# A change to a kernel

A Trainium2 kernel in raw Bass. Each change is traced through the code before it is run; then its result is given, and at the end why.

## The inputs

From the reference program:

~~~python
kernel_name = 'mk_decoder_postln_d4_seqx_r8_6d6d22'
~~~

The reference program's inputs, by name, type and shape:

~~~text
x: float32 [4, 512, 128]
ctx_1024: float32 [4, 154, 128]
mask_BxS2_if1: int32 [4, 154]
mask_BxSxS2_ik0: int32 [4, 512, 154]
mask_BxS2_bk0: bool [4, 154]
L0_attn_Wq: float32 [128, 128]
L0_attn_Wk: float32 [128, 128]
L0_attn_Wv: float32 [128, 128]
L0_xattn_w_q: float32 [128, 128]
L0_xattn_w_k: float32 [128, 128]
L0_xattn_w_v: float32 [128, 128]
L0_xattn_w_o: float32 [128, 128]
L0_ffn_gate_weight: float32 [16, 128]
L0_ffn_e_bias: float32 [16]
L0_ffn_gate_proj: float32 [16, 64, 128]
L0_ffn_up_proj: float32 [16, 64, 128]
L0_ffn_down_proj: float32 [16, 128, 64]
L1_attn_q_proj_weight: float32 [128, 128]
L1_attn_k_proj_weight: float32 [128, 128]
L1_attn_v_proj_weight: float32 [128, 128]
L1_attn_o_proj_weight: float32 [128, 128]
L1_xattn_Wq: float32 [128, 128]
L1_xattn_Wkv: float32 [16, 128]
L1_xattn_Wc: float32 [128, 128]
L1_ffn_ln_g: float32 [128]
L1_ffn_ln_b: float32 [128]
L1_ffn_attn_w: float32 [128, 128]
L1_ffn_attn_b: float32 [128]
L1_ffn_gate_w: float32 [128, 8]
L1_ffn_w1: float32 [8, 128, 512]
L1_ffn_b1: float32 [8, 512]
L1_ffn_w2: float32 [8, 512, 128]
L1_ffn_b2: float32 [8, 128]
L1_ffn_next_w: float32 [128, 128]
L1_ffn_next_b: float32 [128]
L2_attn_wq1: float32 [16, 128, 8]
L2_attn_wk1: float32 [16, 128, 8]
L2_attn_wq2: float32 [16, 128, 8]
L2_attn_wk2: float32 [16, 128, 8]
L2_attn_wv: float32 [16, 128, 8]
L2_attn_ln_gamma: float32 [128]
L2_attn_ln_beta: float32 [128]
L2_attn_lamb: float32 []
L2_xattn_W_kv: float32 [128, 256]
L2_xattn_b_kv: float32 [256]
L2_xattn_W_q: float32 [128, 128]
L2_xattn_b_q: float32 [128]
L2_xattn_W_o: float32 [128, 128]
L2_xattn_b_o: float32 [128]
L2_ffn_gate_w: float32 [128, 64]
L2_ffn_shared_gate_w: float32 [128, 1]
L2_ffn_shared_gate_up_w: float32 [128, 512]
L2_ffn_shared_down_w: float32 [256, 128]
L2_ffn_expert_gate_up_w: float32 [64, 128, 128]
L2_ffn_expert_down_w: float32 [64, 64, 128]
L3_attn_Wqkv: float32 [384, 128]
L3_attn_bqkv: float32 [384]
L3_attn_Wproj: float32 [128, 128]
L3_attn_bproj: float32 [128]
L3_attn_scale: float32 []
L3_xattn_ln_x_g: float32 [128]
L3_xattn_ln_x_b: float32 [128]
L3_xattn_ln_l_g: float32 [128]
L3_xattn_ln_l_b: float32 [128]
L3_xattn_q_gamma: float32 [64]
L3_xattn_k_gamma: float32 [64]
L3_xattn_W_q: float32 [128, 128]
L3_xattn_W_kv: float32 [128, 256]
L3_xattn_W_out: float32 [128, 128]
L3_xattn_b_out: float32 [128]
L3_ffn_Wqkv: float32 [6, 128, 3072]
L3_ffn_q_scale: float32 [6, 64]
L3_ffn_k_scale: float32 [6, 64]
L3_ffn_Wo: float32 [6, 1024, 128]
L3_ffn_ln_g: float32 [6, 128]
L3_ffn_ln_b: float32 [6, 128]
L3_ffn_W1: float32 [6, 128, 682]
L3_ffn_b1: float32 [6, 682]
L3_ffn_W2: float32 [6, 341, 128]
L3_ffn_b2: float32 [6, 128]
~~~

## The kernel

This version passes the check below. Parts that the changes do not touch are left out, as marked.

~~~python
from contextlib import ExitStack
import concourse.bass as bass
from concourse import mybir
F32 = mybir.dt.float32
BF16 = mybir.dt.bfloat16
I32 = mybir.dt.int32
U32 = mybir.dt.uint32
ALU = mybir.AluOpType
ACT = mybir.ActivationFunctionType
AX = mybir.AxisListType
P = 128
B, S, D = 4, 512, 128
CTX = 154
T = B * S
QT = S // P
NT = T // P
# ... lines 17 to 28 left out
def ds(start, size):
    return bass.ds(start, size)
_USED = {}
def room(nc, stack):
    def sbuf(name, shape, dtype=F32):
        _USED[name] = n = _USED.get(name, 0) + 1
        return stack.enter_context(nc.sbuf_tensor(f"{name}_{n}", shape, dtype))
    return sbuf
def signals(nc, stack, *names):
    handles = {}
    for name in (*names, "held"):
        _USED[name] = n = _USED.get(name, 0) + 1
        handles[name] = stack.enter_context(nc.semaphore(f"{name}_{n}"))
    return handles
# ... lines 43 to 48 left out
def hold(engine, s, sem, value):
    engine.wait_ge(sem, value)
    engine.sem_inc(s["held"], 1)
class Chain:
    def __init__(self, engine, sem, before=0):
        self.engine, self.sem, self.before, self.n = engine, sem, before, 0
    def step(self, instruction):
        self.n += 1
        instruction.then_inc(self.sem, 1)
        self.engine.wait_ge(self.sem, self.before + self.n)
class Chip:
    pass
def open_chip(nc, stack):
    g = Chip()
    sbuf = room(nc, stack)
    g.x = sbuf("x_tokens", [P, NT, D])
    g.xT = sbuf("x_transposed", [P, T])
# ... lines 66 to 83 left out
    g.banks = stack.enter_context(nc.psum_tensor("banks", [P, 8, S], F32))
    g.bank = [g.banks[:, i, :] for i in range(8)]
    return g
def load_chip(nc, g, io):
    with ExitStack() as stack:
        s = signals(nc, stack, "loaded", "cast_done", "filled", "cleared", "patterns_done", "columns_ready",
                    "columns_stored")
        with nc.Block() as block:
            @block.tensor
            def _(pe):
                pe.wait_ge(g.cast_loaded, 112)
                pe.wait_ge(s["filled"], 1)
# ... lines 96 to 100 left out
            def _(sp):
                sp.dma_start(g.x[:, :, :], io["x"].rearrange("b (t p) d -> p (b t) d", p=P)).then_inc(s["loaded"], 16)
                sp.dma_start(g.xT[:, :], io["xT"]).then_inc(s["loaded"], 16)
# ... lines 104 to 115 left out
            def _(dve):
                nc.vector.memset(g.ones_bf[:, :], 1.0).then_inc(s["filled"], 1)
                nc.vector.memset(g.power[:, :], -0.5).then_inc(s["filled"], 1)
                nc.vector.memset(g.zero[:, :], 0.0).then_inc(s["filled"], 1)
                nc.vector.memset(g.ones[:, :], 1.0).then_inc(s["filled"], 1)
# ... lines 121 to 128 left out
            def _(act):
                act.wait_ge(s["filled"], 4)
                nc.scalar.activation(g.warm[:, :], g.zero[:, :], ACT.Exp).then_inc(s["filled"], 1)
        clear(nc, s)
def finish(nc, g, source, y, w_out=None, bias_row=None):
    with ExitStack() as stack:
        sbuf = room(nc, stack)
        yT = sbuf("fin_yT", [P, 2, S])
# ... lines 137 to 147 left out
        with nc.Block() as block:
# ... lines 149 to 208 left out
            def _(act):
# ... lines 210 to 219 left out
                if source == "heads":
                    for b in range(B):
# ... lines 222 to 224 left out
                        nc.scalar.activation(yT[:, b % 2, :], g.bank[b % 2][:, :], ACT.Copy).then_inc(s["yT_evacuated"], 1)
# ... lines 226 to 247 left out
    def __init__(self, w, context, parts, bias=None):
        self.w, self.context, self.parts, self.bias = w, context, parts, bias
# ... lines 250 to 254 left out
        sbuf = room(nc, stack)
        nk = CTX if values.context else S
        whole = g.ctxT if values.context else g.xT
# ... lines 258 to 338 left out
def attend(nc, g, q_parts, k_parts, rows, out, context, causal=False, key_bias=None, mask=None):
# ... lines 340 to 343 left out
    C = n_kt
# ... lines 345 to 349 left out
    RING = 4
    QUAD = PAIRS // 2
    with ExitStack() as stack:
        sbuf = room(nc, stack)
# ... lines 354 to 374 left out
        def after(engine, name, count):
            if not isinstance(count, int) or count > 0:
                engine.wait_ge(s[name], count)
        def pairs_of(slot, engine):
            slot(0, 0, 0)
            with engine.Fori(0, B - 1) as b:
                for a in range(1, PAIRS):
                    slot(b * PAIRS + a, b, a)
                slot(b * PAIRS + PAIRS, b + 1, 0)
            for a in range(1, PAIRS):
                slot((B - 1) * PAIRS + a, B - 1, a)
# ... lines 386 to 453 left out
        def pe_turned(pe, n, ring, k):
# ... lines 455 to 458 left out
            for e in range(2):
# ... lines 460 to 462 left out
                nc.tensor.matmul(t_bank[e][:, q0:S], k_stack[ring][rows_e, k0:k0 + P], q_stack[ring][rows_e, q0:S],
                                 start=plain, stop=True, skip_group_check=True).then_inc(s["turned_ready"], 1)
# ... lines 465 to 528 left out
        def pool_rows(pool, b, a, u, quad):
            hold(pool, s, s["values_done"], quad * C + C)
            nc.gpsimd.tensor_copy(pair_rows[u][:, :, :, 0:DH + 1],
                                  tile_rows[:, ds(b * n_kt, n_kt), ds(a * 2, 2), :]).then_inc(s["rows_copied"], 1)
# ... lines 533 to 544 left out
        with nc.Block() as block:
# ... lines 546 to 557 left out
            def _(pe):
# ... lines 559 to 581 left out
                pe.sem_inc(s["max_turned"], 2)
                pe.sem_inc(s["values_done"], C)
                pe.sem_inc(s["heads_ready"], 1)
                pe.wait_ge(s["filled"], fills)
# ... lines 586 to 604 left out
            def _(act):
# ... lines 606 to 619 left out
                act.sem_inc(s["exp_done"], 4)
                act.sem_inc(s["headsT_copied"], 1)
# ... lines 622 to 627 left out
            def _(pool):
                pool.wait_ge(s["filled"], fills)
# ... lines 630 to 640 left out
            def _(dve):
# ... lines 642 to 651 left out
                dve.sem_inc(s["max_done"], 4)
                dve.sem_inc(s["out_done"], 1)
                for buffer in cleared:
                    nc.vector.memset(buffer[:, :], 0.0).then_inc(s["filled"], 1)
                for buffer in pair_rows:
                    nc.vector.memset(buffer[:, :, :, :], 0.0).then_inc(s["filled"], 1)
                dve.wait_ge(s["filled"], fills)
# ... lines 659 to 668 left out
def load(nc, g, copies, ones=(), zeros=()):
    with ExitStack() as stack:
        s = signals(nc, stack, "loaded", "filled")
        with nc.Block() as block:
# ... lines 673 to 678 left out
            def _(dve):
                for buffers, value in ((ones, 1.0), (zeros, 0.0)):
                    for dst in buffers:
                        nc.vector.memset(dst, value).then_inc(s["filled"], 1)
# ... lines 683 to 687 left out
        sbuf = room(nc, stack)
# ... lines 689 to 712 left out
        sbuf = room(nc, stack)
# ... lines 714 to 725 left out
        sbuf = room(nc, stack)
# ... lines 727 to 754 left out
def count_best_rows(nc, g, w_q, iota, ones_column, key_bias, taken):
    with ExitStack() as stack:
        sbuf = room(nc, stack)
# ... lines 758 to 764 left out
        with nc.Block() as block:
            @block.tensor
            def _(pe):
                with pe.Fori(0, B) as b:
# ... lines 769 to 771 left out
                    for t in range(QT):
                        nc.tensor.matmul(g.bank[1 + t][:, 0:CTX], qT[:, t * P:(t + 1) * P],
                                         g.ctxT[:, ds(b * CTX, CTX)], start=True, stop=True).then_inc(s["scores_ready"], 1)
# ... lines 775 to 812 left out
def differential_attention_2(nc, g, io):
    with ExitStack() as stack:
        sbuf = room(nc, stack)
        w = {n: sbuf(f"w_{n}", [P, D]) for n in ("q1", "k1", "q2", "k2", "v")}
        parts = {n: sbuf(f"{n}_parts", [P, 3, T], BF16) for n in ("q1", "k1", "q2", "k2")}
# ... lines 818 to 828 left out
def differ(nc, g, out, gamma, beta, lamb):
    with ExitStack() as stack:
        sbuf = room(nc, stack)
# ... lines 832 to 837 left out
        with nc.Block() as block:
            @block.gpsimd
            def _(pool):
                with pool.Fori(0, B) as b:
# ... lines 842 to 846 left out
            def _(dve):
# ... lines 848 to 853 left out
                with dve.Fori(0, B) as b:
                    here = ds(b * QT, QT)
# ... lines 856 to 877 left out
def context_attention_2(nc, g, io):
    with ExitStack() as stack:
        sbuf = room(nc, stack)
# ... lines 881 to 894 left out
        with ExitStack() as inner:
            s = signals(nc, inner, "masked")
# ... lines 897 to 907 left out
def spread_experts(nc, g, combine, n_experts, parts):
    with ExitStack() as stack:
        sbuf = room(nc, stack)
        split = sbuf("split", [P, 3, NT, n_experts], BF16)
        left = sbuf("split_left", [P, NT, n_experts])
        s = signals(nc, stack, "split_done", "turned", "stored")
        with nc.Block() as block:
# ... lines 915 to 922 left out
            def _(pe):
                pe.wait_ge(s["split_done"], 4)
                for n in range(3 * B):
# ... lines 926 to 928 left out
                    for t in range(QT):
                        ins = nc.tensor.matmul(g.bank[n % 4][0:n_experts, t * P:(t + 1) * P],
# ... lines 931 to 934 left out
            def _(act):
                for n in range(3 * B):
                    j, b = n % 3, n // 3
                    act.wait_ge(s["turned"], n + 1)
                    nc.scalar.activation(parts[0:n_experts, j, b * S:(b + 1) * S], g.bank[n % 4][0:n_experts, :],
                                         ACT.Copy).then_inc(s["stored"], 1)
        clear(nc, s)
def router_logits(nc, g, w, n_out, logits):
    with ExitStack() as stack:
        s = signals(nc, stack, "ready", "stored")
        with nc.Block() as block:
            @block.tensor
            def _(pe):
                for t in range(NT):
                    ins = nc.tensor.matmul(g.bank[t // QT][:, (t % QT) * P:(t % QT) * P + n_out],
                                           g.xT[:, t * P:(t + 1) * P], w[:, 0:n_out], start=True, stop=True)
# ... lines 951 to 959 left out
def choose_top(nc, step, choice, n_experts, k, top, buf):
    v = choice[:, :, 0:n_experts]
    def wide(x):
        return x.unsqueeze(2).to_broadcast([P, NT, n_experts])
    for t in range(NT):
        step(nc.vector.max(top[:, t, :], choice[:, t, 0:n_experts]))
    least = wide(top[:, :, k - 1])
    step(nc.vector.tensor_tensor(buf.above[:, :, :], v, least, ALU.is_gt))
    step(nc.vector.tensor_tensor(buf.equal[:, :, :], v, least, ALU.is_equal))
    step(nc.vector.tensor_reduce(buf.count[:, :], buf.above[:, :, :], AX.X, ALU.add))
    step(nc.vector.tensor_scalar(buf.count[:, :], buf.count[:, :], -1.0, float(k), ALU.mult, ALU.add))
    step(nc.vector.tensor_tensor_scan(buf.order[:, :, :].rearrange("p t e -> p (t e)"),
                                      buf.goes_on[:, :, :].rearrange("p t e -> p (t e)"),
                                      buf.equal[:, :, :].rearrange("p t e -> p (t e)"), 0.0, ALU.mult, ALU.add))
    step(nc.vector.tensor_tensor(buf.order[:, :, :], buf.order[:, :, :], wide(buf.count[:, :]), ALU.is_le))
    step(nc.vector.tensor_tensor(buf.order[:, :, :], buf.order[:, :, :], buf.equal[:, :, :], ALU.mult))
    step(nc.vector.tensor_tensor(buf.chosen[:, :, :], buf.order[:, :, :], buf.above[:, :, :], ALU.add))
class TopBuffers:
    def __init__(self, sbuf, n_experts):
        self.above = sbuf("top_above", [P, NT, n_experts])
        self.equal = sbuf("top_equal", [P, NT, n_experts])
        self.order = sbuf("top_order", [P, NT, n_experts])
        self.chosen = sbuf("top_chosen", [P, NT, n_experts])
        self.goes_on = sbuf("top_goes_on", [P, NT, n_experts])
# ... lines 984 to 1066 stand in the diff
            @block.vector
            def _(dve):
# ... lines 1069 to 1083 stand in the diff
def grouped_experts_0(nc, g, io):
    E, G, K = 16, 4, 4
    with ExitStack() as stack:
        sbuf = room(nc, stack)
        yT = sbuf("yT", [P, T])
        parts = sbuf("combine_parts", [E, 3, T], BF16)
        select = sbuf("expert_select", [E, E // 2 * P], BF16)
        with ExitStack() as inner:
            sbuf = room(nc, inner)
            w, bias, choose_f = sbuf("router_w", [P, E]), sbuf("router_bias", [P, E]), sbuf("select_f", [E, E // 2 * P])
            logits, scores = sbuf("router_logits", [P, NT, E]), sbuf("router_scores", [P, NT, E])
            choice = sbuf("router_choice", [P, NT, E])
            pair, best2 = sbuf("pair_sum", [P, NT, G]), sbuf("best_two", [P, NT, G])
            wins, rank = sbuf("group_wins", [P, NT]), sbuf("group_rank", [P, NT, G])
            top = sbuf("top8", [P, NT, 8])
            total = sbuf("total", [P, NT])
            buf = TopBuffers(sbuf, E)
            load(nc, g, [(w[:, :], io["L0_ffn_gate_weight"]), (bias[:, :], io["L0_ffn_e_bias"]),
                         (choose_f[:, :], io["c_select16"]), (buf.goes_on[:, :, :], io["c_goes_on16"])])
            router_logits(nc, g, w, E, logits)
            s = signals(nc, inner, "exp_done", "routed")
            with nc.Block() as block:
# ... lines 1106 to 1109 left out
                def _(dve):
                    step = Chain(dve, s["routed"]).step
                    tt, ts = nc.vector.tensor_tensor, nc.vector.tensor_scalar
                    step(nc.vector.tensor_copy(select[:, :], choose_f[:, :]))
# ... lines 1114 to 1137 left out
                    step(nc.vector.tensor_reduce(total[:, :], scores[:, :, :], AX.X, ALU.add))
                    step(ts(total[:, :], total[:, :], 1e-20, None, ALU.add))
                    step(nc.vector.reciprocal(total[:, :], total[:, :]))
                    step(tt(scores[:, :, :], scores[:, :, :], total[:, :].unsqueeze(2).to_broadcast([P, NT, E]), ALU.mult))
            clear(nc, s)
            spread_experts(nc, g, scores, E, parts)
        experts(nc, g, io["L0_ffn_pairs"], E // 2, E, parts, select, yT)
        finish(nc, g, "transposed", yT)
def limited_experts_2(nc, g, io):
    E, K, CAPACITY = 64, 8, 64
    C = E + 1
    n_pairs = E // 2 + 2
    with ExitStack() as stack:
        sbuf = room(nc, stack)
        yT = sbuf("yT", [P, T])
        parts = sbuf("combine_parts", [C, 3, T], BF16)
        select = sbuf("expert_select", [C, n_pairs * P], BF16)
        with ExitStack() as inner:
            sbuf = room(nc, inner)
            w, choose_f = sbuf("router_w", [P, C]), sbuf("select_f", [C, n_pairs * P])
            logits, combine = sbuf("router_logits", [P, NT, C]), sbuf("combine", [P, NT, C])
            probs = sbuf("router_probs", [P, NT, E])
            most, total = sbuf("router_most", [P, NT]), sbuf("total", [P, NT])
# ... lines 1161 to 1170 left out
            s = signals(nc, inner, "shifted", "exp_done", "routed", "chosen_done", "counted")
            with nc.Block() as block:
# ... lines 1173 to 1178 left out
                def _(pe):
                    pe.wait_ge(s["chosen_done"], 1)
                    for t in range(NT):
                        dst = g.bank[t // 8][:, (t % 8) * E:(t % 8 + 1) * E]
                        nc.tensor.matmul(dst, before[:, :], chosen[:, t, :], start=True, stop=False,
                                         skip_group_check=True)
                        ins = nc.tensor.matmul(dst, all_ones[:, :], running[:, t, :], start=False, stop=True,
                                               skip_group_check=True)
                    ins.then_inc(s["counted"], 1)
                @block.vector
                def _(dve):
# ... lines 1190 to 1193 left out
                    step(nc.vector.tensor_copy(select[:, :], choose_f[:, :]))
# ... lines 1195 to 1200 left out
                    step(nc.vector.tensor_reduce(total[:, :], probs[:, :, :], AX.X, ALU.add))
                    step(nc.vector.reciprocal(total[:, :], total[:, :]))
                    step(tt(probs[:, :, :], probs[:, :, :], wide(total[:, :]), ALU.mult))
# ... lines 1204 to 1208 left out
                    dve.sem_inc(s["chosen_done"], 1)
                    step(tt(probs[:, :, :], probs[:, :, :], buf.chosen[:, :, :], ALU.mult))
                    step(nc.vector.tensor_reduce(total[:, :], probs[:, :, :], AX.X, ALU.add))
                    step(nc.vector.reciprocal(total[:, :], total[:, :]))
                    step(tt(probs[:, :, :], probs[:, :, :], wide(total[:, :]), ALU.mult))
# ... lines 1214 to 1221 left out
            spread_experts(nc, g, combine, C, parts)
        experts(nc, g, io["L2_ffn_pairs"], n_pairs, C, parts, select, yT)
        finish(nc, g, "transposed", yT)
def fixed_experts_1(nc, g, io):
    E, F = 8, 4
    PACK = 2 * F * P + F + 1
    with ExitStack() as stack:
        sbuf = room(nc, stack)
# ... lines 1230 to 1234 left out
        with ExitStack() as inner:
# ... lines 1236 to 1243 left out
            with nc.Block() as block:
# ... lines 1245 to 1256 left out
                def _(dve):
                    with dve.Fori(0, B // 2) as i:
                        for u in range(2):
                            b = i * 2 + u
                            nc.vector.tensor_copy(z[:, u], g.x[:, ds(b * QT, QT), :]).then_inc(s["z_done"], 1)
# ... lines 1262 to 1307 left out
        with ExitStack() as inner:
            sbuf = room(nc, inner)
            w = [sbuf(f"fixed_w{u}", [P, PACK]) for u in range(2)]
            hidden = [sbuf(f"fixed_h{u}", [P, F, 2 * P]) for u in range(2)]
# ... lines 1312 to 1315 left out
            w_loaded = (s["w_loaded0"], s["w_loaded1"])
            x_view = xaT[:, :].rearrange("p (m n) -> p m n", m=2)
            o_view = outT[:, :].rearrange("p (m n) -> p m n", m=2)
            with nc.Block() as block:
                @block.sync
                def _(sp):
                    with sp.Fori(0, E // 2) as i:
                        for u in range(2):
                            sp.wait_ge(s["y_done"], i * 2 + u + 1)
                            sp.dma_start(w[u][:, :], io["L1_ffn_experts"][ds(i * 2 + u, 1), :, :].rearrange(
                                "e p n -> p (e n)")).then_inc(w_loaded[u], 16)
                @block.tensor
                def _(pe):
                    with pe.Fori(0, E // 2) as i:
                        for u in range(2):
                            e = i * 2 + u
                            pe.wait_ge(w_loaded[u], i * 16 + 16)
# ... lines 1333 to 1347 left out
                        for u in range(2):
                            e = i * 2 + u
                            pe.wait_ge(s["y_done"], e + 3)
# ... lines 1351 to 1354 left out
                def _(act):
                    act.sem_inc(s["h_done"], 8)
                    act.sem_inc(s["y_done"], 2)
                    nc.scalar.activation(scrap[:, :], g.zero[:, :], ACT.Gelu).then_inc(s["warmed"], 1)
                    with act.Fori(0, E // 2) as i:
# ... lines 1360 to 1367 left out
                        for u in range(2):
                            e = i * 2 + u
                            act.wait_ge(s["y_ready"], e + 1)
                            nc.scalar.activation(y[u][:, :], g.bank[4 + u][:, 0:256], ACT.Identity,
                                                 bias=w[u][:, PACK - 1:PACK]).then_inc(s["y_done"], 1)
# ... lines 1373 to 1378 left out
                    act.wait_ge(s["warmed"], 1)
                    nc.scalar.activation(scrap[:, :], g.zero[:, :], ACT.Exp).then_inc(s["warmed"], 1)
            clear(nc, s)
        finish(nc, g, "transposed", outT)
def linear_attention_3(nc, g, io):
    SMALL = 1e-3
    with ExitStack() as stack:
        sbuf = room(nc, stack)
# ... lines 1387 to 1402 left out
        with nc.Block() as block:
            @block.tensor
            def _(pe):
                with pe.Fori(0, B) as b:
# ... lines 1407 to 1413 left out
                    pe.wait_ge(s["y_done"], b * 2 + 2)
# ... lines 1415 to 1417 left out
            def _(act):
                act.sem_inc(s["out_done"], 1)
# ... lines 1420 to 1427 left out
            def _(dve):
                dve.sem_inc(s["lin_done"], 3)
                with dve.Fori(0, B) as b:
# ... lines 1431 to 1453 left out
                    nc.vector.tensor_tensor(kv[:, :], feat[0][:, :], kv_sum[:, :], ALU.mult).then_inc(s["y_done"], 1)
                    dve.wait_ge(s["y_done"], b * 2 + 1)
                    nc.vector.tensor_tensor(y[:, :], kv[:, :], above[:, :], ALU.mult).then_inc(s["y_done"], 1)
        clear(nc, s)
        finish(nc, g, "transposed", outT)
def sparse_or_soft_attention_0(nc, g, io):
    with ExitStack() as stack:
        sbuf = room(nc, stack)
# ... lines 1462 to 1465 left out
        with ExitStack() as inner:
# ... lines 1467 to 1469 left out
            with nc.Block() as block:
                @block.vector
                def _(dve):
# ... lines 1473 to 1475 left out
                    dve.wait_ge(s["total"], 1)
# ... lines 1477 to 1480 left out
                def _(pe):
                    pe.wait_ge(s["summed"], 2)
                    nc.tensor.matmul(g.bank[0][:, 0:1], all_ones[:, :], absolute[:, :], start=True,
                                     stop=True).then_inc(s["total"], 1)
# ... lines 1485 to 1502 left out
def sorted_attention(nc, g, w, flag, no_flag, y):
    steps = list(sorting_steps())
    with ExitStack() as stack:
        sbuf = room(nc, stack)
# ... lines 1507 to 1521 left out
        with nc.Block() as block:
            @block.gpsimd
            def _(pool):
                with pool.Fori(0, B // 2) as i:
                    for u in range(2):
                        nc.gpsimd.tensor_copy(src[u][:, :], g.xT[:, ds((i * 2 + u) * S, S)]).then_inc(s["src_copied"], 1)
# ... lines 1528 to 1575 left out
            def _(act):
# ... lines 1577 to 1608 left out
                act.sem_inc(s["qk_copied"], 1)
                act.sem_inc(s["v_copied"], 1)
                act.sem_inc(s["scores_copied"], 2)
                act.sem_inc(s["turned_copied"], 2)
                act.sem_inc(s["y_copied"], 1)
                act.sem_inc(s["y_ready"], 2)
# ... lines 1615 to 1621 left out
            def _(dve):
                def sort(b, u, step, chain):
                    src_buf, dst = scores[u], buf_a
                    for size, mirrored in steps:
                        half = size // 2
# ... lines 1627 to 1633 left out
                        nc.vector.tensor_tensor(o[:, :, 0:half], low, high_back, ALU.max).then_inc(s["chain"], 1)
                        nc.vector.tensor_tensor(o[:, :, half:size], low_back, high, ALU.min).then_inc(s["chain"], 1)
# ... lines 1636 to 1639 left out
                nc.vector.memset(ones[:, :], 1.0).then_inc(s["filled"], 1)
                dve.wait_ge(s["filled"], 1)
                dve.sem_inc(s["soft_scaled"], 1)
                dve.sem_inc(s["turned"], 1)
# ... lines 1644 to 1683 left out
def latent_attention_3(nc, g, io):
    HEADS, WIDE = 2, 64
# ... lines 1686 to 1689 left out
        sbuf = room(nc, stack)
# ... lines 1691 to 1700 left out
def latent_projections(nc, g, io, qT, kT, v, bias_columns, bias_rows, w_out, b_out):
    HEADS, WIDE = 2, 64
# ... lines 1703 to 1705 left out
        sbuf = room(nc, stack)
# ... lines 1707 to 1924 left out
def latent_heads(nc, g, qT, kT, v, bias_columns, bias_rows, headsT):
    HEADS, WIDE = 2, 64
    TILES = QT + 2
    RING = 4
    LAST = TILES - 1
    narrow = CTX - P
    with ExitStack() as stack:
        sbuf = room(nc, stack)
# ... lines 1933 to 1948 left out
        def half(e):
# ... lines 1950 to 1952 left out
        with nc.Block() as block:
            @block.tensor
            def _(pe):
# ... lines 1956 to 1978 left out
                def turned(b, k):
# ... lines 1980 to 1987 left out
                    for e in range(HEADS):
                        nc.tensor.matmul(g.bank[4 + e][:, :], kT[b][half(e), k * P:(k + 1) * P], qT[b][half(e), :],
                                         start=False, stop=True, skip_group_check=True).then_inc(s["turned_ready"], 1)
# ... lines 1991 to 2008 left out
                pe.wait_ge(s["filled"], fills)
# ... lines 2010 to 2027 left out
            def _(act):
# ... lines 2029 to 2053 left out
                act.wait_ge(s["filled"], fills)
# ... lines 2055 to 2064 left out
            def _(pool):
                def add(b, k):
# ... lines 2067 to 2069 left out
                    for e in range(HEADS):
                        total = totals[b % 2][e]
# ... lines 2072 to 2076 left out
                def split(b):
# ... lines 2078 to 2080 left out
                    parts = max_parts[:, :, :, :].rearrange("p q e i -> p e q i")
                    nc.gpsimd.tensor_copy(parts[:, :, :, 0], minus_max[:, :, :]).then_inc(s["first_done"], 1)
                    pool.wait_ge(s["first_done"], b + 1)
                    nc.gpsimd.tensor_tensor(left[:, :, :], minus_max[:, :, :], parts[:, :, :, 0], ALU.subtract).then_inc(s["left_done"], 1)
                    pool.wait_ge(s["left_done"], b + 1)
                    nc.gpsimd.tensor_copy(parts[:, :, :, 1], left[:, :, :]).then_inc(s["second_done"], 1)
                    pool.wait_ge(s["second_done"], b + 1)
                    nc.gpsimd.tensor_tensor(parts[:, :, :, 2], left[:, :, :], parts[:, :, :, 1], ALU.subtract).then_inc(s["third_done"], 1)
                pool.wait_ge(s["filled"], fills)
# ... lines 2090 to 2096 left out
            def _(dve):
# ... lines 2098 to 2113 left out
                nc.vector.memset(ones[:, :], 1.0).then_inc(s["filled"], 1)
                nc.vector.memset(ones_bf[:, :], 1.0).then_inc(s["filled"], 1)
                nc.vector.memset(max_parts[:, :, :, :], 0.0).then_inc(s["filled"], 1)
                for e in range(HEADS):
                    nc.vector.memset(last_probs[e][:, :], 0.0).then_inc(s["filled"], 1)
# ... lines 2119 to 2128 left out
def local_attention_layers_3(nc, g, io):
    LAYERS, HEADS, WIDE = 6, 16, 64
    HP = HEADS * WIDE // P
# ... lines 2132 to 2137 left out
    half = WIDE // 2
# ... lines 2139 to 2145 left out
    with ExitStack() as stack:
        sbuf = room(nc, stack)
        yT = sbuf("loc_yT", [P, T])
# ... lines 2149 to 2200 left out
        def when(engine, name, count):
            if not isinstance(count, int) or count > 0:
                engine.wait_ge(s[name], count)
# ... lines 2204 to 2212 left out
        with nc.Block() as block:
            @block.sync
            def _(sp):
# ... lines 2216 to 2224 left out
                def whole_layer(layer, following, u):
# ... lines 2226 to 2229 left out
                    sp.dma_start(w_o[:, :], io["L3_ffn_Wo"][ds(layer, 1)]).then_inc(s["o_loaded"], 16)
# ... lines 2231 to 2233 left out
                    sp.dma_start(pack[:, :], io["L3_ffn_pack"][ds(layer, 1)]).then_inc(s["pack_loaded"], 16)
# ... lines 2235 to 2315 left out
            def _(pe):
# ... lines 2317 to 2346 left out
                def turned(n, u):
                    when(pe, "heads_done", n)
                    pe.wait_ge(s["rows_copied"], n + 1)
                    for h in range(2):
                        nc.tensor.matmul(g.bank[4 + h][:, 0:SPAN], adder_of[h][:, :], adder[:, :],
                                         start=True, stop=False, skip_group_check=True)
                    for j in (*range(NB), -1):
                        for r in range(2):
                            for i, cols, qs in blocks(r):
# ... lines 2356 to 2358 left out
                                for h in range(2):
                                    rows = slice(h * WIDE, (h + 1) * WIDE)
                                    ins = nc.tensor.matmul(g.bank[4 + h][r * BLOCK:(r + 1) * BLOCK, cols],
                                                           kT[u][rows, key:key + BLOCK],
                                                           qT[u][rows, r * HALF + qs.start:r * HALF + qs.stop],
                                                           start=False, stop=(j == -1), skip_group_check=True)
                    ins.then_inc(s["turned_ready"], 1)
                def direct(m, u):
# ... lines 2367 to 2371 left out
                    for h in range(2):
                        nc.tensor.matmul(g.bank[2 + h][:, 0:SPAN], g.ident_bf[:, :], band_direct[:, :, :],
                                         start=True, stop=False, skip_group_check=True)
                    for t in range(QT):
                        for e in range(2):
                            first = (2 * t + e) * BLOCK
                            for h in range(2):
                                rows = slice(h * WIDE, (h + 1) * WIDE)
                                ins = nc.tensor.matmul(g.bank[2 + h][e * BLOCK:(e + 1) * BLOCK, t * SEEN:(t + 1) * SEEN],
                                                       qT[u][rows, first:first + BLOCK], kT[u][rows, first:first + SEEN],
                                                       start=False, stop=(t == QT - 1), skip_group_check=True)
                    ins.then_inc(s["direct_ready"], 1)
                def values(n, u):
                    pe.wait_ge(s[f"edge_sent{u}"], n * 8 + (16 - 8 * u))
                    hold(pe, s, s["exp_done"], n * 2 + 2)
                    for first, of_v in ((0, True), (HALF, False)):
                        for j in (*range(NB), -1):
                            for r in range(2):
                                keys = slice(r * BLOCK, (r + 1) * BLOCK)
                                for i, cols, qs in blocks(r):
                                    if i != j:
                                        continue
                                    for h in range(2):
# ... lines 2395 to 2401 left out
                                        ins = nc.tensor.matmul(g.bank[4 + r][at, first + qs.start:first + qs.stop], lhs,
                                                               probs[keys, h, cols], start=(j == 0 and of_v),
                                                               stop=False, skip_group_check=True)
# ... lines 2405 to 2423 left out
                def hidden(f, banks, at, name):
# ... lines 2425 to 2436 left out
                def batch(k, f):
                    now = ((k // B) % 2) * (HP * QKV)
                    following = (((k + 1) // B) % 2) * (HP * QKV)
                    for hp in range(HP):
# ... lines 2441 to 2456 left out
                        if f is not None and hp == 1:
                            pe.wait_ge(s["y_half_done"], f + 1)
# ... lines 2459 to 2464 left out
                        if f is not None and hp == LAST:
                            pe.wait_ge(s["y_done"], f + 2)
# ... lines 2467 to 2469 left out
                        if f is not None:
# ... lines 2471 to 2476 left out
                            if hp == 4:
                                pe.wait_ge(s["pack_loaded"], (f // B) * 16 + 16)
                                pe.wait_ge(s["v_copied"], n + 2)
                                hidden(f, GATE_BANKS, INNER, "gate_ready")
                            if hp == 5:
                                pe.wait_ge(s["v_copied"], n + 2)
                                hidden(f, A_BANKS, 0, "a_ready")
                            if hp == 6:
                                feed_back(f)
                        values(n, u)
                pe.wait_ge(s["qkv_loaded"], 16)
                pe.wait_ge(s["xs_done"], 2)
                pe.wait_ge(s["xv_done"], 1)
                pe.wait_ge(s["band_done"], 2 * QT + 7)
                pe.wait_ge(s["heads_picked"], 16 * 4)
                qk(0, 0, 0)
                qk(0, 0, 1)
                project_v(0, 0)
                turn_qk(0)
                qk(1, QKV, 0)
                qk(1, QKV, 1)
# ... lines 2498 to 2504 stand in the diff
                project_out(f, 0)
                pe.wait_ge(s["y_half_done"], f + 1)
                project_out(f, 1)
                turn_shifted(f)
                turn_z(f)
                hidden(f, GATE_BANKS, INNER, "gate_ready")
                pe.wait_ge(s["gelu_done"], f * NC + NC)
                hidden(f, A_BANKS, 0, "a_ready")
                feed_back(f)
            @block.scalar
            def _(act):
                def square_part(m, j):
                    act.wait_ge(s["qk_ready"], m * 2 + (j + 1))
                    when(act, "norms_done", m * 2 + (j - 1))
                    nc.scalar.activation(square[:, 2 * j:2 * j + 2, :].rearrange("p t d -> p (t d)"), g.bank[3 * j][:, :],
                                         ACT.Square).then_inc(s["squared"], 1)
                def inverse_norms(m, j):
# ... lines 2522 to 2552 left out
                def lower_half(b):
                    nc.scalar.activation(xs[0:64, :], yT[0:64, ds(b * S, S)], ACT.Copy).then_inc(s["xs_done"], 1)
# ... lines 2555 to 2566 left out
                def gelus(f):
                    nc.scalar.preload_act_table_set("gelu_and_others")
                    for i, c in enumerate(CHUNK_ORDER):
                        width = CHUNKS[c][1]
                        act.wait_ge(s["gate_ready"], f * NC + (i + 1))
# ... lines 2572 to 2575 left out
                def batch(k, f):
                    for hp in range(HP):
# ... lines 2578 to 2586 left out
                        if hp == 5:
                            when(act, "y_done", k)
# ... lines 2589 to 2617 left out
                with act.Fori(1, BATCHES) as k:
# ... lines 2619 to 2626 left out
            def _(dve):
                def groups(view):
                    return view.rearrange("p t (e d) -> p (t e) d", d=WIDE)
                def rotate(m, j):
# ... lines 2631 to 2635 left out
                    src = g.bank[3 * j][:, :].rearrange("p (e two d) -> p e two d", two=2, d=half)[:, :, ::-1, :]
                    nc.vector.tensor_tensor(
                        sin_part[:, tiles, :].rearrange("p t (e two d) -> p (t e) two d", two=2, d=half), src,
                        table[:, 1, tiles, :].rearrange("p t (e two d) -> p (t e) two d", two=2, d=half),
# ... lines 2640 to 2667 left out
                def upper_half(b):
                    nc.vector.tensor_copy(xs[64:P, 1:S], yT[64:P, ds(b * S, S - 1)]).then_inc(s["xs_done"], 1)
# ... lines 2670 to 2677 left out
                def add_out(f, part):
                    dve.wait_ge(s["o_ready"], f * 2 + (part + 1))
                    if part == 0:
                        nc.vector.tensor_tensor(y_b[:, :], yT[:, ds((f % B) * S, S)], g.bank[7][:, :],
                                                ALU.add).then_inc(s["y_half_done"], 1)
                        return
                    dve.wait_ge(s["y_half_done"], f + 1)
# ... lines 2685 to 2708 left out
                def new_state(f):
                    dve.wait_ge(s["f_ready"], f + 1)
                    nc.vector.scalar_tensor_tensor(yT[:, ds((f % B) * S, S)], g.bank[6][:, :], pack[:, G_AT + 2:G_AT + 3],
                                                   y_b[:, :], ALU.add, ALU.add).then_inc(s["y_done"], 1)
                def batch(k, f, new_layer=None):
                    for hp in range(HP):
                        n = k * HP + hp
                        if not isinstance(n, int) or n > 0:
                            before = (hp - 1) % HP
                            if hp == 0:
                                parts = None if k_minus(k, 2) is None else (k - 1) * 2
                            else:
                                parts = None if f is None else f * 2 + 1 + before // (HP // 2)
# ... lines 2722 to 2747 left out
                dve.sem_inc(s["y_done"], 1)
                nc.vector.tensor_copy(yT[:, :], g.xT[:, :]).then_inc(s["state_ready"], 1)
# ... lines 2750 to 2844 left out
        on = np.ones((P, NT, e), np.float32)
# ... lines 2846 to 2866 left out
def _lay_out(lay, np):
# ... lines 2868 to 2887 left out
    down = np.concatenate([lay.pop("L2_ffn_expert_down_w").reshape(32, P, D),
# ... lines 2889 to 2938 left out
~~~

## The check

Each version is built for the chip and then run in the instruction-level simulator with its race detector on. The run must end, and the outputs must be finite and agree with the reference within bounds. A version can fail by a data race, a semaphore race, a deadlock, NaN or inf, wrong values, a read of memory that it has not written, or a refusal by the build. The simulator fills memory that was never written with NaN and refuses most reads of bytes that still belong to an earlier tile. The race detector takes semaphore waits and drains, with what follows from them, as order. Queue order serves between TensorE's matmuls and transposes, except in the row-tile case below; on another engine it does not order a compute instruction's write after an earlier compute instruction's read, whatever the distance. It also counts as data races, when nothing orders them, two engines on one PSUM bank and 32-partition quadrant, reads included; two matmuls from different row tiles of one tiling mode into one bank and quadrant; and two Pool instructions in which different Q7 cores both read or both write the same 16 partitions, the cores being counted from each operand's start partition. A wait on an engine's compute instruction covers its earlier compute instructions. Most reads of SBUF or PSUM bytes last written under another tensor's name are refused, padding included.

## Change 1, to the kernel above

~~~diff
--- before.py
+++ after.py
@@ -984,83 +984,87 @@
         self.count = sbuf("top_count", [P, NT])
 def experts(nc, g, weights, n_pairs, n_experts, parts, select, yT):
     half = T // 2
+    RING, LOOPED = 4, (n_pairs - 2) // 4
     with ExitStack() as stack:
         sbuf = room(nc, stack)
-        w = [sbuf(f"expert_w{u}", [P, 3 * P]) for u in range(2)]
+        w = [sbuf(f"expert_w{u}", [P, 3 * P]) for u in range(RING)]
         gated = [sbuf(f"gated{i}", [P, S]) for i in range(2)]
         product = [sbuf(f"product{i}", [P, S]) for i in range(2)]
         hidden = [sbuf(f"hidden{i}", [P, S]) for i in range(2)]
         nothing = sbuf("nothing", [P, S], BF16)
         scrap = sbuf("scrap", [P, 1])
-        s = signals(nc, stack, "filled", "w_loaded0", "w_loaded1", "w_used", "up_ready", "gated_done", "product_done",
-                    "hidden_done", "y_done", "y_half_done", "y_stored", "warmed")
-        w_loaded = (s["w_loaded0"], s["w_loaded1"])
+        s = signals(nc, stack, "filled", "w_loaded0", "w_loaded1", "w_loaded2", "w_loaded3", "gate_ready", "up_ready",
+                    "weight_ready", "gated_done", "product_done", "hidden_done", "y_done", "y_half_done", "y_stored",
+                    "warmed")
+        w_loaded = [s[f"w_loaded{u}"] for u in range(RING)]
         banks = [g.bank[2:5], g.bank[5:8]]
+        def pairs_of(engine, h, step):
+            with engine.Fori(0, LOOPED) as i:
+                for c in range(RING):
+                    step(i * RING + c, h * n_pairs + c, i, False)
+            for m in range(LOOPED * RING, n_pairs):
+                step(m, h * n_pairs + m, 0, m == n_pairs - 1)
         with nc.Block() as block:
             @block.sync
             def _(sp):
-                with sp.Fori(0, 2) as h:
-                    with sp.Fori(0, n_pairs // 2) as i:
-                        for u in range(2):
-                            m = h * n_pairs + i * 2 + u
-                            sp.wait_ge(s["w_used"], m + 1)
-                            sp.dma_start(w[u][:, :], weights[ds(i * 2 + u, 1), :, :].rearrange("a p n -> p (a n)")
-                                         ).then_inc(w_loaded[u], 16)
+                for h in range(2):
+                    def fetch(m, total, i, last):
+                        u = total % RING
+                        sp.wait_ge(s["y_done"], i * (2 * RING) + (2 * total + 6))
+                        sp.dma_start(w[u][:, :], weights[ds(m, 1), :, :].rearrange("a p n -> p (a n)")
+                                     ).then_inc(w_loaded[u], 16)
+                    pairs_of(sp, h, fetch)
             @block.tensor
             def _(pe):
-                def up(h, a, m, u, blk):
-                    n = m * 2 + blk
-                    pe.wait_ge(s["hidden_done"], n + 1)
-                    x = g.xT[:, ds(h * half + blk * S, S)]
+                def up(h, m, total, i, blk):
+                    u, x = total % RING, g.xT[:, h * half + blk * S:h * half + (blk + 1) * S]
+                    if blk == 0:
+                        pe.wait_ge(w_loaded[u], i * 16 + (total // RING + 1) * 16)
+                    pe.wait_ge(s["hidden_done"], i * (2 * RING) + (2 * total + blk + 1))
                     gate_bank, up_bank, weight_bank = banks[blk]
-                    nc.tensor.matmul(gate_bank[:, :], w[u][:, 0:P], x, start=True, stop=True)
-                    nc.tensor.matmul(up_bank[:, :], w[u][:, P:2 * P], x, start=True, stop=True)
+                    nc.tensor.matmul(gate_bank[:, :], w[u][:, 0:P], x, start=True,
+                                     stop=True).then_inc(s["gate_ready"], 1)
+                    nc.tensor.matmul(up_bank[:, :], w[u][:, P:2 * P], x, start=True,
+                                     stop=True).then_inc(s["up_ready"], 1)
                     for j in range(3):
-                        ins = nc.tensor.matmul(weight_bank[:, :], select[0:n_experts, ds(a * P, P)],
-                                               parts[0:n_experts, j, ds(h * half + blk * S, S)],
+                        ins = nc.tensor.matmul(weight_bank[:, :], select[0:n_experts, ds(m * P, P)],
+                                               parts[0:n_experts, j, h * half + blk * S:h * half + (blk + 1) * S],
                                                start=(j == 0), stop=(j == 2))
-                    ins.then_inc(s["up_ready"], 1)
-                def down(m, u, blk):
-                    pe.wait_ge(s["hidden_done"], m * 2 + (blk + 3))
-                    ins = nc.tensor.matmul(g.bank[blk][:, :], w[u][:, 2 * P:3 * P], hidden[blk][:, :],
-                                           start=False, stop=True, skip_group_check=True)
-                    ins.then_inc(s["y_done"], 1)
-                pe.sem_inc(s["w_used"], 2)
-                pe.sem_inc(s["y_done"], 2)
+                    ins.then_inc(s["weight_ready"], 1)
+                def down(total, i, blk):
+                    u = total % RING
+                    pe.wait_ge(s["hidden_done"], i * (2 * RING) + (2 * total + blk + 3))
+                    nc.tensor.matmul(g.bank[blk][:, :], w[u][:, 2 * P:3 * P], hidden[blk][:, :],
+                                     start=False, stop=True, skip_group_check=True).then_inc(s["y_done"], 1)
+                pe.sem_inc(s["y_done"], 2 * RING + 4)
                 pe.wait_ge(s["filled"], 1)
-                with pe.Fori(0, 2) as h:
-                    pe.wait_ge(s["y_stored"], h * 2 + 2)
+                for h in range(2):
+                    if h:
+                        pe.wait_ge(s["y_stored"], 2)
                     for blk in range(2):
                         nc.tensor.matmul(g.bank[blk][:, :], nothing[:, 0:P], nothing[:, :], start=True, stop=True)
-                    with pe.Fori(0, n_pairs // 2) as i:
-                        m = h * n_pairs + i * 2
-                        pe.wait_ge(w_loaded[0], h * (8 * n_pairs) + i * 16 + 16)
-                        up(h, i * 2, m, 0, 0)
-                        up(h, i * 2, m, 0, 1)
-                        down(m, 0, 0)
-                        pe.wait_ge(w_loaded[1], h * (8 * n_pairs) + i * 16 + 16)
-                        up(h, i * 2 + 1, m + 1, 1, 0)
-                        down(m, 0, 1)
-                        pe.drain().then_inc(s["w_used"], 1)
-                        up(h, i * 2 + 1, m + 1, 1, 1)
-                        down(m + 1, 1, 0)
-                        down(m + 1, 1, 1)
-                        pe.drain().then_inc(s["w_used"], 1)
+                    def both(m, total, i, last):
+                        up(h, m, total, i, 1)
+                        down(total, i, 0)
+                        if not last:
+                            up(h, m + 1, total + 1, i, 0)
+                        down(total, i, 1)
+                    up(h, 0, h * n_pairs, 0, 0)
+                    pairs_of(pe, h, both)
                     pe.drain().then_inc(s["y_half_done"], 1)
             @block.scalar
             def _(act):
-                act.sem_inc(s["y_stored"], 2)
                 nc.scalar.activation(scrap[:, :], g.zero[:, :], ACT.Silu).then_inc(s["warmed"], 1)
-                with act.Fori(0, 2) as h:
+                for h in range(2):
                     with act.Fori(0, n_pairs) as a:
                         for blk in range(2):
-                            n = h * (n_pairs * 2) + a * 2 + blk
-                            act.wait_ge(s["up_ready"], n + 1)
+                            n = a * 2 + (h * (n_pairs * 2) + blk)
+                            act.wait_ge(s["gate_ready"], n + 1)
                             act.wait_ge(s["product_done"], n + 1)
                             nc.scalar.activation(gated[blk][:, :], banks[blk][0][:, :], ACT.Silu).then_inc(s["gated_done"], 1)
                     act.wait_ge(s["y_half_done"], h + 1)
                     for blk in range(2):
-                        nc.scalar.activation(yT[:, ds(h * half + blk * S, S)], g.bank[blk][:, :],
+                        nc.scalar.activation(yT[:, h * half + blk * S:h * half + (blk + 1) * S], g.bank[blk][:, :],
                                              ACT.Copy).then_inc(s["y_stored"], 1)
                 act.wait_ge(s["warmed"], 1)
                 nc.scalar.activation(scrap[:, :], g.zero[:, :], ACT.Exp).then_inc(s["warmed"], 1)
@@ -1069,15 +1073,17 @@
                 nc.vector.memset(nothing[:, :], 0.0).then_inc(s["filled"], 1)
                 dve.sem_inc(s["hidden_done"], 2)
                 dve.sem_inc(s["product_done"], 2)
-                with dve.Fori(0, 2) as h:
+                for h in range(2):
                     with dve.Fori(0, n_pairs) as a:
                         for blk in range(2):
-                            n = h * (n_pairs * 2) + a * 2 + blk
+                            n = a * 2 + (h * (n_pairs * 2) + blk)
                             dve.wait_ge(s["gated_done"], n + 1)
+                            dve.wait_ge(s["up_ready"], n + 1)
                             nc.vector.tensor_tensor(product[blk][:, :], gated[blk][:, :], banks[blk][1][:, :],
                                                     ALU.mult).then_inc(s["product_done"], 1)
                             dve.wait_ge(s["product_done"], n + 3)
-                            dve.wait_ge(s["y_done"], n + 1)
+                            dve.wait_ge(s["weight_ready"], n + 1)
+                            dve.wait_ge(s["y_done"], n + (2 * RING + 3))
                             nc.vector.tensor_tensor(hidden[blk][:, :], product[blk][:, :], banks[blk][2][:, :],
                                                     ALU.mult).then_inc(s["hidden_done"], 1)
         clear(nc, s)
@@ -2498,7 +2504,7 @@
                 direct(0, 0)
                 batch(0, None)
                 with nc.Fori(1, BATCHES, engines=(mybir.EngineType.PE,), hint_back_edge=True,
-                             head_slot={mybir.EngineType.PE: 110}) as k:
+                             head_slot={mybir.EngineType.PE: 160}) as k:
                     batch(k, k - 1)
                 f = BATCHES - 1
                 pe.wait_ge(s["v_copied"], BATCHES * HP + 1)
~~~

### Trace

1. The hunks in order.
 - `experts` setup: `RING, LOOPED = 4, (n_pairs - 2) // 4`. `w` grows from two to four buffers of [P, 384] F32. Semaphore `w_used` goes; `w_loaded2`, `w_loaded3`, `gate_ready` and `weight_ready` come. Helper `pairs_of` is new.
 - SP: the loop over `h` becomes Python, and the gate moves from `w_used` to `y_done`.
 - PE: `up` gets three increments and its own `w_loaded` wait, `down` increments `y_done`, the start credit is 12, and both drains for `w_used` go. Banks 0-7 are touched.
 - ACT: waits `gate_ready`; the `y_stored` credit is gone; yT slices are static.
 - DVE: new waits on `up_ready` and `weight_ready`, and `y_done` is compared with n + 11.
 - A later attention layer: `head_slot` for PE goes from 110 to 160.

2. Trips of `pairs_of`. The callers pass n_pairs = 16/2 = 8 and 64/2 + 2 = 34.
 - For 8: LOOPED = 1, loop pairs 0..3, tail 4..7.
 - For 34: LOOPED = 8, loop pairs 0..31, tail 32 and 33.
 - Every pair appears once, and `m == n_pairs - 1` is true only at 7 or 33, always in the tail. In the loop `both` asks for `m + 1`, at most 4 or 32, which is inside `select` (n_pairs * P columns).
 - In the loop the real pair number is T = total + 4i.

3. Does the slot stay right when h = 1 and 34 is not a multiple of 4? `u = total % RING` with total = 34 + c gives slots 2, 3, 0, 1. Adding 4i leaves the slot unchanged. Pair 33 used slot 1, so the sequence continues at slot 2. At c = 3, `up(h, m + 1, total + 1, i, 0)` uses (37 + 1) % 4 = 2, the slot of real pair 38 + 4i. SP uses the same formula, so loader and reader agree.

4. The load count. Slot u receives one load per four pairs, so pair T needs (T // 4 + 1) * 16. The wait `i * 16 + (total // RING + 1) * 16` is the same number. Checks:
 - T = 0 gives 16, and T = 4 reached from i = 0, c = 3 gives 32.
 - T = 34 gives 144: slot 2 was loaded by 2, 6, ..., 30 (eight loads) and then 34, nine loads, 144.
 - T = 67 gives 272: slot 3 has 17 loads, 272.
 The wait stands only where `blk == 0`; the blk 1 matmuls and both downs come later on PE, behind it.

5. Can a fetch overwrite weights still being read, with the drains gone? SP waits `i * 8 + 2 * total + 6`, or 2T + 6. `y_done` is 12 plus completed downs.
 - T = 0..3 need 6, 8, 10, 12: credit alone, into fresh slots.
 - T = 4 needs 14, two downs, pair 0 complete.
 - T = 38 needs 82, 70 downs, which are pairs 0..34; slot 2 was last used by pair 34.
 - T = 67 needs 140, 128 downs, pairs 0..63; slot 3 was last used by 63.
 The last down of pair T-4 is also the last reader of its slot. The earlier up matmuls precede it, and the Trainium skill's page "TensorE: Matmul & The Clock Gate" says matmuls start and complete in program order. Its increment is attached to the matmul, so it is a completion signal. Weight loads may be pulled ahead, but only to earlier times, and a stationary load for T itself sits behind the PE wait of step 4. The write is ordered.

6. Can two DMAs share one `w_loaded[u]` in flight? The DMA page warns that such a count mixes. The load of T follows down(T-4, 1), which follows PE's wait for load T-4. So only one load per semaphore is open, and the previous wait has passed. No ambiguous wait arises.

7. The PE order, with n = 2T + blk: up 0, up 1, down 0, up 2, down 1, up 3, down 2. up n waits `hidden_done` n + 1; with DVE's credit of 2 that means hidden n-2 is done. down n waits n + 3, hidden n done.
 DVE's hidden n waits `y_done` n + 11, i.e. n - 1 downs, the last being down n-2, the previous reader of `hidden[blk]`. That down stands before up n on PE. Is there a cycle? hidden n needs up n and down n-2; down n-2 needs hidden n-2. Each points to a smaller n. The old constants (credit 2, wait n + 1) had the same gap of one as 12 and 11. SP's load of T needs only downs through T-4, and up(T, 0) stands after down(T-1, 0). No deadlock.

8. Split signals and PSUM banks. ACT now reads bank 2 or 5 after `gate_ready` n + 1 while PE writes the neighbouring banks: different banks, no collision. DVE reads bank 3 or 6 after `up_ready` n + 1 and bank 4 or 7 after `weight_ready` n + 1. Each matmul before its increment is the last writer of that bank, three accumulating ones in the weight bank. Reuse at n + 2 needs hidden n, which follows product n through `product_done` n + 3, which follows gated n. All three readers are finished.

9. SBUF reuse of `gated` and `product`. ACT writes `gated[blk]` at n after `product_done` n + 1, product n-2 done. DVE writes `product[blk]` at n after `gated_done` n + 1; gated n follows `gate_ready` n + 1, whose matmul followed `hidden_done` n + 1, so hidden n-2 has read it. Issuing the gate increment earlier does not weaken this, because the wait precedes the gate matmul.

10. The change of half. PE at h = 1 waits `y_stored` 2, which ACT raises only by its two copies after `y_half_done` 1, a drain. Only then do the zero matmuls restart banks 0 and 1. At h = 0 no wait is needed inside this block. ACT's h = 1 copies wait `y_half_done` 2. DVE at n = 2 * n_pairs has its counts running on: `a * 2 + (h * (n_pairs * 2) + blk)` is 68 for a = 0 with 34 pairs, and PE's up there waits 69. No restart of a count is missed.

11. Semaphore sources. `y_done` has one engine incrementing, PE, first the credit 12 and then matmuls behind it. `hidden_done` and `product_done` have DVE alone. `clear` still follows the Block for all names in `s`; the new names are in the `signals` call. The final loads are all waited for by PE.

12. Operands and values. The matmul slices of `xT` and `parts` are the same columns written statically, h * 1024 + blk * 512. The `start`/`stop` flags are unchanged, and bank 0/1 sums are in the same pair order. SBUF grows by 2 * 1536 = 3072 bytes per partition in `experts`; the total cannot be formed from the printed lines.

13. `head_slot` 160 names no buffer or semaphore. How the builder uses it is in no printed line, and the Trainium skill does not say. By its name and the neighbouring `hint_back_edge` it places the loop head in the instruction stream, which would follow the changed PE code length. Nothing printed turns it into a data fault.

14. Weighing. No data or semaphore fault was found. The riskiest new access is the DMA into `w[u]` with the drains removed; `sp.wait_ge(s["y_done"], i * (2 * RING) + (2 * total + 6))` closes it at every trip tested. What remains is the unseen space total and the `head_slot` handling. The forecast is a pass.

Verdict before the run: it passes the check (chance of passing: 90 in 100).

### Result

The version passed the check. It also gave the right result on a Trainium2 chip.

## Why change 1 passed

A near version failed with a data race:

~~~text
RaceCondition: Single-core race (core 0)
WRITE(expert_w0_1) without proper synchronization with prior op WRITE(expert_w0_1) that updates w_loaded0_1 to 16, but this WRITE only waited on w_loaded0_1 >= 0. Both are SDMA packets (numbered per (queue, engine) ring, over the whole run, in the order their producers registered them): prior is packets on HWDGE queue of SP (qSPDynamicHW) engines 0,1,2,3,4,5,6,7,8,9,10,11,12,13,14,15 (#80 on engine 0); current is packets on HWDGE queue of SP (qSPDynamicHW) engines 0,1,2,3,4,5,6,7,8,9,10,11,12,13,14,15 (#84 on engine 0): same ring (engine 0), but no packet from #80 up to (not including) #84 car [cut]
[cut]
~~~

From that version to this one:

~~~diff
--- before.py
+++ after.py
@@ -1011,5 +1011,5 @@
                     def fetch(m, total, i, last):
                         u = total % RING
-                        sp.wait_ge(s["y_done"], i * (2 * RING) + (2 * total + 4))
+                        sp.wait_ge(s["y_done"], i * (2 * RING) + (2 * total + 6))
                         sp.dma_start(w[u][:, :], weights[ds(m, 1), :, :].rearrange("a p n -> p (a n)")
                                      ).then_inc(w_loaded[u], 16)
~~~

The risk lies in refilling a ring slot without the old `w_used` drains. PE starts with `pe.sem_inc(s["y_done"], 2 * RING + 4)`, a credit of 12. The passing `fetch` waits for 2T + 6, T being the running pair number. Pairs 0 to 3 need at most 12 and go into fresh buffers. Pair 4 needs 14, so two `down` matmuls must have completed, which finishes pair 0. Those matmuls stand behind PE's wait on `w_loaded[0]` for 16 and are the last readers of `w[0]`. The increment rides on the matmul, and the Trainium skill's "TensorE: Matmul & The Clock Gate" says matmuls complete in program order.

The near version waits for 2T + 4. Pair 4 then needs 12, which the credit alone meets. SP can issue the second load of `w[0]` with nothing showing that the first has landed. The message names this: two writes of `expert_w0_1`, packets #80 and #84 on engine 0, the first taking `w_loaded0_1` to 16, the second having waited only for 0. Both are on one SP queue, and the DMA page says that a shared queue does not order completion. By the count, the new load could also overtake pair 0's matmul reads; the message does not show that pair.

The trace in hindsight. The forecast was right. Step 5 decided it: its values 14 for pair 4, 82 for pair 38 and 140 for pair 67 recount correctly, giving 2, 70 and 128 completed downs. Step 6 adds the order between two loads of one slot, which is the pair that the near version's message reports. Step 12 left the space total open and step 13 left `head_slot` open as a builder matter; the pass settles both for this build. The chip run, which gave the right result, is separate evidence from the simulator pass.

To carry over. When a ring of DMA buffers is gated by a shared progress count with an initial credit, compute the wait of the first refill of slot 0 and check that it exceeds the credit by every completion of the slot's last reader.
